# Selective state-space scan with residual, then a dynamically quantized linear layer

A Trainium2 kernel in raw Bass, and a series of changes to it. Each change is traced through the code, then its result is given.

The kernel walks 32 chunks of 512 tokens, each as four tiles of 128 tokens and four blocks of 128 channels, with 16 states per channel. The scalar engine makes the decays in `A`, the tensor engine puts the scaled inputs into the `PB` banks, the vector engine scans each block, and GPSIMD multiplies the result by the C rows. `th` transposes the products back and sums all states and the skip term in the `Y` banks, from which `gather` adds them to `X`. A second normalisation, a per-token quantization and a matmul with the integer weights follow. Each engine has its own queue, filled in the order of `place`, and only counted semaphores order work between engines.

## The inputs

The reference program's inputs, by name, type and shape:

~~~text
L0_attn_x: float32 [8, 2048, 512]
L0_attn_A_log: float32 [512, 16]
L0_attn_D: float32 [512]
L0_attn_x_proj_w: float32 [96, 512]
L0_attn_dt_proj_w: float32 [512, 64]
L0_attn_dt_proj_b: float32 [512]
L0_ffn_weight_q: int8 [512, 512]
L0_ffn_weight_scale: float32 [512]
L0_ffn_bias: float32 [512]
~~~

## The kernel

This version passes the check below. Parts that the changes do not touch are left out, as marked.

~~~python
import concourse.bass as bass
from concourse import mybir
from contextlib import ExitStack
PERIOD = 1000
PLACES = {
        "act_b": (-254, -225, -223, -180, -180, -169, -139, -106, -105, -62, -29, 24, 33, 33, 72, 72, 108,
        108, 146, 157, 241, 241, 241, 241, 252, 361, 367, 382, 382, 385, 401, 518, 554, 554, 554, 555, 564,
        565, 582, 590, 675, 700),
        "add_b": (1370,),
        "add_c": (2141,),
        "aggr0": (-1134,),
        "amax": (1155,),
        "ascale": (1263,),
        "b_c": (-452,),
        "bc_out": (-478,),
        "bias_p": (20000, 20001, 20002, 20003),
        "carry": (32, 51, 110, 154, 208, 294, 329, 354, 528, 560, 594, 645, 663, 754, 829, 932),
        "centre": (1370, 1370, 1371, 1380),
        "d_t": (-442, -407, -375, -369),
        "decay": (-186, -185, -149, -113, -61, -58, -33, -7, -6, 30, 37, 37, 37, 37, 62, 62, 62, 109, 129,
        139, 142, 142, 142, 142, 180, 197, 197, 197, 222, 222, 222, 280, 280, 284, 299, 303, 347, 347, 414,
        470, 472, 509, 515, 515, 520, 530, 530, 537, 600, 633, 635, 635, 662, 662, 662, 662, 662, 662, 662,
# ... lines 23 to 79 left out
FIRST = {
# ... lines 81 to 152 left out
LAST = {
# ... lines 154 to 196 left out
def build(nc, cs, dg, b4, x, a_log, d_skip, wxp, wdt, dt_b, wq, ws, bias, out):
# ... lines 198 to 202 left out
    ALU = mybir.AluOpType
    ACT = mybir.ActivationFunctionType
    B, LB, D, NS = x.shape[0], 2048, 512, 16
    L = 512
    T = L // 128
    KB = D // 128
    NCH = B * LB // L
    CPB = LB // L
    END = NCH - 1
    MAGIC = 12582912.0
    NX = 4
    ROWS = {2: 4, 5: 4, 8: 4, 11: 4, 14: 4, 15: 2}
    DIAG = tuple(ROWS)
    SCALED = tuple(n for n in range(NS) if ROWS.get(n, 0) < T)
    BYACT = tuple((n, j) for n in SCALED for j in range(ROWS.get(n, 0), T))
    NPB = 3
    NXP = 1
    NXA = T - NXP
    NB, NDG = len(SCALED), len(DIAG)
    W = NDG * T * 128
    NA, ND, NG, NR = 7, 3, 2, 4
    xf = x.rearrange("b l d -> (b l) d")
    of = out.rearrange("b l d -> (b l) d")
    AX = mybir.AxisListType
    ctx = ExitStack()
    with ctx:
        def sb(name, shape, dt=fp32):
            return ctx.enter_context(nc.sbuf_tensor(name, shape, dt))
        def ps(name, shape, dt=fp32):
            return ctx.enter_context(nc.psum_tensor(name, shape, dt))
        def sem(name):
            return ctx.enter_context(nc.semaphore(name))
        X = [sb(f"X{i}", [128, T, D]) for i in range(NX)]
        XN = [sb(f"XN{i}", [128, T, D]) for i in range(2)]
        DEL = [sb(f"DEL{i}", [128, KB, L]) for i in range(2)]
        CB = sb("CB", [128, 4 * NG, L])
        XT = sb("XT", [128, KB, L])
        XP = sb("XP", [97, L])
        BC = [sb(f"BC{i}", [128, T, NS]) for i in range(2)]
        A = [sb(f"A{i}", [128, KB, L]) for i in range(NA)]
        DB = [sb(f"DB{i}", [128, T, D]) for i in range(ND)]
        DG = sb("DG", [128, NR, T, 128])
        CAR = sb("CAR", [128, NS, KB])
        C = sb("C", [128, T, D])
        QT = sb("QT", [128, T, KB, 128], bf16)
        ST = sb("ST", [128, T, 6])
        MV = sb("MV", [128, T, 2])
        SX = sb("SX", [128, 3, T])
        SM = sb("SM", [128, 4, T])
        PW = sb("PW", [128, 4, T])
        RO = sb("RO", [128, 4, T])
        AM = sb("AM", [128, 4, T])
        ones = sb("ones", [128, 128])
        eps = sb("eps", [128, 2])
        idf = sb("idf", [128, 128])
        wqb = sb("wqb", [128, KB, D], bf16)
        wxs = sb("wxs", [128, KB, 96])
        wds = sb("wds", [97, D])
        al = sb("al", [128, KB, NS])
        ae = sb("ae", [128, KB, NS])
        an = sb("an", [128, KB, NS])
        dd = sb("dd", [128, KB, 128])
        dks = sb("dks", [128, KB])
        wsb = sb("wsb", [128, D])
        bib = sb("bib", [128, D])
        one = sb("one", [1, 128], bf16)
        big = sb("big", [1, D], bf16)
        CQ = C[:, 0:T // 2, :].rearrange("p t d -> p (t d)").bitcast(int16)
        CT = C[:, T // 2:T, :].rearrange("p t d -> p (t d)").bitcast(int16).rearrange("p (b r) -> p b r", r=128)
        PB = [ps(f"PB{i}", [128, L]) for i in range(NPB)]
        Y = [ps(f"Y{i}", [128, D]) for i in range(T)]
        PM = ps("PM", [128, 512])
        s_w = sem("s_w")
        s_w2 = sem("s_w2")
        s_w3 = sem("s_w3")
        s_xl = [sem(f"s_xl{i}") for i in range(NX)]
        s_x0 = [sem(f"s_x0{j}") for j in range(T)]
        s_id = sem("s_id")
        s_one = sem("s_one")
        s_zero = sem("s_zero")
        s_zd = [sem(f"s_zd{i}") for i in range(2)]
        s_ae = sem("s_ae")
        s_an = sem("s_an")
        s_wb = sem("s_wb")
        s_db = sem("s_db")
        s_car = sem("s_car")
# ... lines 289 to 295 left out
        s_dy = sem("s_dy")
        s_y = sem("s_y")
        s_exp = sem("s_exp")
        s_tb = sem("s_tb")
        s_th = sem("s_th")
        s_scan = sem("s_scan")
        s_bn = sem("s_bn")
# ... lines 303 to 337 left out
        s_tr = sem("s_tr")
        s_qe = sem("s_qe")
        s_mm = sem("s_mm")
        s_o = sem("s_o")
        s_xb = sem("s_xb")
        s_fp = sem("s_fp")
        s_fv = sem("s_fv")
        s_end = sem("s_end")
        s_oa = sem("s_oa")
        s_op = sem("s_op")
        s_b4 = sem("s_b4")
        s_xo = [sem(f"s_xo{i}") for i in range(2)]
        s_ab = [sem(f"s_ab{i}") for i in range(2)]
        s_ac = [sem(f"s_ac{i}") for i in range(2)]
        block = ctx.enter_context(nc.Block())
        def bank(p, i):
            return PM if p else Y[i]
        def bank_q(p, j):
            return PM if p < END else Y[j]
        def place(name, i, p):
            if p == 0 and i < len(FIRST.get(name, ())):
                return FIRST[name][i]
            if p == END and name in LAST:
                return PERIOD * p + LAST[name][i]
            return PERIOD * p + PLACES[name][i]
        def run(**tasks):
            for _, name, i, p in sorted((place(name, i, p), name, i, p) for name in tasks
                                        for i in range(len(PLACES[name])) for p in range(NCH)):
                tasks[name](p, i)
        def car_done(s):
            full, k = divmod(s + 1, NS)
            return (full - full // CPB) * NS + (k if full % CPB != CPB - 1 else 0)
        def scaled(s):
            full, k = divmod(s + 1, NS)
            return full * NB + len([n for n in SCALED if n < k])
        def loaded(p):
            return 16 * (p // NX + (1 if p % NX else 0))
        def rows(p):
            return XN[(p + 1) % 2] if p == END else C
        def diag_unit(e):
            return NS * (e // NDG) + DIAG[e % NDG]
        def scaled_unit(m):
            return NS * (m // NB) + SCALED[m % NB]
        @block.sync
        def _(sp):
            def load(p):
                i = p % NX
                if p >= NX:
                    sp.wait_ge(s_xo[(p - NX) % 2], 16 * ((p - NX) // 2 + 1))
                    sp.wait_ge(s_c, T * (p - NX + 1))
                sp.dma_start(X[i][:, :, :], xf[p * L:(p + 1) * L, :].rearrange("(t p) d -> p t d", p=128))\
                  .then_inc(s_xl[i], 16)
            def later(p):
                if p >= 2:
                    load(p)
            def store_c(p):
                sp.wait_ge(s_xpe, p + 1)
                if p >= 2:
                    for q in range(4 * p - 4 - NG, 4 * p - 4):
                        sp.wait_ge(s_cb[q % NG], 16 * (q // NG + 1))
                sp.dma_start(cs[p % 2], XP[80:96, :]).then_inc(s_cs, 16)
            def load_c(p, q):
                sp.wait_ge(s_cs, 16 * (p + 1))
                i = 4 * p + q
                if i >= NG:
                    sp.wait_ge(s_mul, 4 * (i - NG) + 4)
                sp.dma_start(CB[:, 4 * (i % NG):4 * (i % NG) + 4, :],
                             cs[p % 2, 4 * q:4 * q + 4, :].partition_broadcast(128)).then_inc(s_cb[i % NG], 16)
            def store_g(p):
                sp.wait_ge(s_bce, p + 1)
                if p <= 1:
                    sp.wait_ge(s_zd[p], 16)
                if p >= 2:
                    for e in range(NDG * (p - 2), NDG * (p - 1)):
                        sp.wait_ge(s_dgl[e % NR], 16 * (e // NR + 1))
                diagonals = dg[p % 2, 0:128 * (W + 1)].rearrange("(p w) -> p w", w=W + 1)[:, 0:W]\
                    .rearrange("p (n j c) -> p n j c", n=NDG, c=128)
                for d, n in enumerate(DIAG):
                    sp.dma_start(diagonals[:, d, :, 0], BC[p % 2][:, :, n], allow_slow_non_contiguous=True)\
                      .then_inc(s_dgs, 16)
            def load_g(p, d):
                e = NDG * p + d
                sp.wait_ge(s_dgs, 16 * NDG * (p + 1))
                if e >= NR:
                    sp.wait_ge(s_tb, 4 * diag_unit(e - NR) + 4)
                elif e == NR - 1:
                    sp.wait_ge(s_zd[1], 16)
                sp.dma_start(DG[:, e % NR, :, :],
                             dg[p % 2, 0:128 * W].rearrange("(p n j c) -> p n j c", p=128, n=NDG, c=128)[:, d, :, :])\
                  .then_inc(s_dgl[e % NR], 16)
            def put_x(p):
                if p == END:
                    return
                sp.wait_ge(s_y, T * (p + 1))
                sp.dma_start(of[p * L:(p + 1) * L, :].rearrange("(t p) d -> p t d", p=128), X[p % NX][:, :, :])\
                  .then_inc(s_xo[p % 2], 16)
            def turn(p):
                if p == END:
                    return
                sp.wait_ge(s_c, T * (p + 1))
                sp.dma_start_transpose(CT, CQ).then_inc(s_tr, 16)
            def blank(i, r):
                sp.dma_start(dg[i, 0:128 * W].rearrange("(p n w) -> p n w", p=128, n=NDG),
                             DG[:, r, :, :].rearrange("p j c -> p (j c)").unsqueeze(1).broadcast_to([128, NDG, T * 128]))\
                  .then_inc(s_zd[i], 16)
# ... lines 443 to 452 left out
            def late(p, i):
                if p:
                    return
                if i == 1:
                    blank(1, NR - 1)
# ... lines 458 to 467 left out
            def put_last(p, j):
                if p == END:
                    sp.wait_ge(s_fp if j < 2 else s_fv, j % 2 + 1)
                    sp.dma_start(of[p * L + j * 128:p * L + (j + 1) * 128, :], rows(p)[:, j, :]).then_inc(s_end, 16)
            run(put_last=put_last, late=late, turn=lambda p, i: turn(p), load=lambda p, i: later(p), store_c=lambda p, i: store_c(p), load_c=load_c,
                store_g=lambda p, i: store_g(p), load_g=load_g, put_x=lambda p, i: put_x(p))
# ... lines 474 to 480 left out
        def _(gp):
# ... lines 482 to 493 left out
            gp.wait_ge(s_one, 1)
            gp.affine_select(out=idf[:, :], in_=ones[:, :], compare_op=ALU.is_equal, fill=0.0,
                             base=0, pattern=[[-1, 128]], channel_multiplier=1).then_inc(s_id, 1)
            def shift0(p):
                gp.wait_ge(s_rs, p + 1)
                if p >= 1:
                    gp.wait_ge(s_xn, NXA * p)
                gp.tensor_tensor(SM[:, 3, :], SM[:, 2, :], SM[:, 1, :], ALU.mult).then_inc(s_sh, 1)
            def xn_p(p, i):
                j = NXA + i
                if i == 0:
                    gp.wait_ge(s_sh, p + 1)
                    if p >= 2:
                        gp.wait_ge(s_tb, 4 * NS * (p - 1))
                gp.tensor_scalar(XN[p % 2][:, j, :], X[p % NX][:, j, :], SM[:, 2, j:j + 1], SM[:, 3, j:j + 1],
                                 ALU.mult, ALU.add).then_inc(s_xnp, 1)
                if p == 0 and i == NXP - 1:
                    skip()
            def skip():
                gp.wait_ge(s_ae, 1)
                gp.tensor_scalar(an[:, :, :], ae[:, :, :], -1.0, 1.0, ALU.mult, ALU.mult).then_inc(s_an, 1)
                gp.wait_ge(s_id, 1)
                gp.wait_ge(s_w, 80)
                for g in range(KB):
                    gp.tensor_scalar(dd[:, g, :], idf[:, :], dks[:, g:g + 1], 1.0, ALU.mult, ALU.mult).then_inc(s_dd, 1)
            def ascale(p):
                if p >= 1:
                    gp.wait_ge(s_st, p)
                gp.wait_ge(s_ir, p + 1)
                gp.tensor_tensor(PW[:, 3, :], PW[:, 1, :], RO[:, 3, :], ALU.mult).then_inc(s_qu, 1)
                gp.wait_ge(s_qu, p + 1)
                gp.tensor_tensor(RO[:, 1, :], PW[:, 3, :], RO[:, 2, :], ALU.add).then_inc(s_as, 1)
                gp.wait_ge(s_as, p + 1)
                gp.wait_ge(s_pv, p + 1)
                gp.tensor_tensor(AM[:, 0, :], RO[:, 0, :], RO[:, 1, :], ALU.mult).then_inc(s_z, 1)
                gp.wait_ge(s_z, p + 1)
                if p >= 1:
                    gp.wait_ge(s_oa, T * p)
                gp.tensor_scalar(AM[:, 1, :], AM[:, 0, :], 2e-6 * D, 1.0 / (254.0 * D), ALU.max, ALU.mult).then_inc(s_zm, 1)
            def step(p):
                if p == END:
                    gp.wait_ge(s_st, p)
                gp.wait_ge(s_k, p + 1)
                gp.tensor_tensor(AM[:, 3, :], AM[:, 2, :], RO[:, 0, :], ALU.mult).then_inc(s_st, 1)
            def times_c(k, n):
                s = NS * k + n
                if s == NS * NCH - 1:
                    gp.wait_ge(s_cb[s // 4 % NG], 16 * (s // 4 // NG + 1))
                    for g in range(KB):
                        gp.wait_ge(s_scan, 4 * s + g + 1)
                        gp.tensor_tensor(A[s % NA][:, g, :], A[s % NA][:, g, :], CB[:, s % (4 * NG), :],
                                         ALU.mult).then_inc(s_mg, 1)
                    return
                if k % CPB != CPB - 1:
# ... lines 548 to 551 left out
                gp.tensor_tensor(A[s % NA][:, :, :], A[s % NA][:, :, :],
                                 CB[:, s % (4 * NG), :].unsqueeze(1).broadcast_to([128, KB, L]), ALU.mult).then_inc(s_mul, 1)
            def centre(p, j):
                if p == END:
                    return
                if j == 0:
                    gp.wait_ge(s_st, p + 1)
                    gp.wait_ge(s_nm, p + 1)
                gp.tensor_scalar(CQ[:, j * D:(j + 1) * D], X[p % NX][:, j, :], SX[:, 1, j:j + 1], AM[:, 3, j:j + 1],
                                 ALU.add, ALU.mult).then_inc(s_c, 1)
            def scale_p(p):
                if p == END:
                    return
                gp.wait_ge(s_oa, T * (p + 1))
                gp.wait_ge(s_w3, 32)
                gp.tensor_tensor(C[:, :, :], C[:, :, :], wsb[:, :].unsqueeze(1).broadcast_to([128, T, D]), ALU.mult)\
                  .then_inc(s_op, 1)
            def add_b(p):
                if p == END:
                    return
                if p == 0:
                    gp.wait_ge(s_b4, 16)
                gp.wait_ge(s_xo[p % 2], 16 * (p // 2 + 1))
                gp.dma_start(of[p * L:(p + 1) * L, :].rearrange("(p t) d -> p (t d)", p=128),
                             b4.rearrange("t d -> (t d)").partition_broadcast(128), accum_op=ALU.add).then_inc(s_ab[p % 2], 16)
            def add_c(p):
                if p == END:
                    return
                gp.wait_ge(s_op, p + 1)
                gp.wait_ge(s_ab[p % 2], 16 * (p // 2 + 1))
                gp.dma_start(of[p * L:(p + 1) * L, :].rearrange("(t p) d -> p t d", p=128), C[:, :, :],
                             accum_op=ALU.add).then_inc(s_ac[p % 2], 16)
            def bias_p(p, j):
                if p == END:
                    gp.wait_ge(s_cl, T)
                    gp.wait_ge(s_w3, 32)
                    gp.tensor_tensor(X[p % NX][:, j, :], X[p % NX][:, j, :], bib[:, :], ALU.add).then_inc(s_xb, 1)
            def last_p(p, j):
                if p == END:
                    gp.wait_ge(s_o, j + 1)
                    gp.wait_ge(s_xb, j + 1)
                    gp.tensor_tensor(rows(p)[:, j, :], rows(p)[:, j, :], X[p % NX][:, j, :], ALU.add).then_inc(s_fp, 1)
            run(bias_p=bias_p, last_p=last_p, shift0=lambda p, i: shift0(p), xn_p=xn_p, ascale=lambda p, i: ascale(p), step=lambda p, i: step(p), centre=centre,
                times_c=times_c, scale_p=lambda p, i: scale_p(p), add_b=lambda p, i: add_b(p), add_c=lambda p, i: add_c(p))
        @block.scalar
        def _(act):
            act.preload_act_table_set("natural_log_exp_and_others")
            def decay(k, i):
                n, g = divmod(i, KB)
                s = NS * k + n
                if n == 0:
                    act.wait_ge(s_del, KB * k + g + 1)
                    if k == 0:
                        act.wait_ge(s_an, 1)
                if g == 0 and s >= NA:
                    act.wait_ge(s_th, 4 * (s - NA + 1))
                act.activation(A[s % NA][:, g, :], DEL[k % 2][:, g, :], ACT.Exp, scale=an[:, g, n:n + 1])\
                   .then_inc(s_exp, 1)
            def carry(k, n):
                s = NS * k + n
                if k % CPB != CPB - 1:
                    act.wait_ge(s_scan, 4 * (s + 1))
                    act.activation(CAR[:, n, :], A[s % NA][:, :, L - 1], ACT.Copy).then_inc(s_car, 1)
            def act_b(k, i):
                n, j = BYACT[i]
# ... lines 617 to 621 left out
                if j == ROWS.get(n, 0):
                    if m >= ND:
                        act.wait_ge(s_tb, 4 * scaled_unit(m - ND) + 4)
                i = act.activation(DB[m % ND][:, j, :], XN[k % 2][:, j, :], ACT.Copy, scale=BC[k % 2][:, j, n:n + 1])
                if j == T - 1:
                    i.then_inc(s_db, 1)
            def log0(p):
                act.wait_ge(s_ag, T * (p + 1))
                if p == 0:
                    act.wait_ge(s_one, 3)
                else:
                    act.wait_ge(s_sh, p)
                act.activation(SM[:, 0, :], MV[:, :, 1], ACT.Ln, bias=eps[:, 0:1]).then_inc(s_ep, 1)
                act.activation(SM[:, 1, :], MV[:, :, 0], ACT.Copy, scale=-1.0).then_inc(s_ep, 1)
            def rstd0(p):
                act.wait_ge(s_ep, 2 * p + 2)
                if p >= 1:
                    act.wait_ge(s_xn, NXA * p)
                    act.wait_ge(s_xnp, NXP * p)
                act.activation(SM[:, 2, :], SM[:, 0, :], ACT.Exp, scale=-0.5).then_inc(s_rs, 1)
            def square(p, j):
                act.wait_ge(s_y, T * p + j + 1)
                if j == 0:
                    act.wait_ge(s_wb, 2)
                    if p == END:
                        act.wait_ge(s_tb, 4 * NS * p)
                    elif p >= 1:
                        act.wait_ge(s_ac[(p - 1) % 2], 16 * ((p - 1) // 2 + 1))
                        act.wait_ge(s_pv, p)
                act.activation(rows(p)[:, j, :], X[p % NX][:, j, :], ACT.Square, bias=SX[:, 0, j:j + 1], scale=-float(D),
                               accum_out=SX[:, 2, j:j + 1]).then_inc(s_sq, 1)
            def var1(p):
                act.wait_ge(s_sq, T * (p + 1))
                if p >= 1:
                    act.wait_ge(s_c, T * p)
                    act.wait_ge(s_st, p)
                act.activation(PW[:, 0, :], SX[:, 2, :], ACT.Ln, bias=eps[:, 0:1], scale=1.0 / D ** 3).then_inc(s_lv, 1)
                act.activation(SX[:, 1, :], SX[:, 0, :], ACT.Copy, scale=-1.0 / D).then_inc(s_nm, 1)
                act.wait_ge(s_lv, p + 1)
                act.activation(RO[:, 0, :], PW[:, 0, :], ACT.Exp, scale=-0.5).then_inc(s_pv, 1)
            def root(p):
                act.wait_ge(s_am, p + (T if p == END else 1))
                if p >= 1:
                    act.wait_ge(s_as, p)
                act.activation(PW[:, 2, :], PW[:, 1, :], ACT.Ln, bias=eps[:, 1:2]).then_inc(s_la, 1)
                act.wait_ge(s_la, p + 1)
                act.activation(RO[:, 2, :], PW[:, 2, :], ACT.Exp, scale=0.5).then_inc(s_ro, 1)
            def xn(p, j):
                if j == 0:
                    act.wait_ge(s_sh, p + 1)
                    if p >= 2:
                        act.wait_ge(s_tb, 4 * NS * (p - 1))
                act.activation(XN[p % 2][:, j, :], X[p % NX][:, j, :], ACT.Identity, bias=SM[:, 3, j:j + 1],
                               scale=SM[:, 2, j:j + 1]).then_inc(s_xn, 1)
                if p == 0 and j == NXA - 1:
                    act.wait_ge(s_w, 80)
                    act.activation(ae[:, :, :], al[:, :, :], ACT.Exp).then_inc(s_ae, 1)
            def xt_out(p, g):
                n = KB * p + g
                if p > 0 or g % 2 == 0:
                    act.wait_ge(s_xt, n + 1)
                    if g == 0 and p >= 1:
                        act.wait_ge(s_dy, T * p)
                    act.activation(XT[:, g, :], bank(p, g)[:, :], ACT.Copy).then_inc(s_xe, 1)
                if p == 0 and g == KB - 1:
                    act.preload_act_table_set("softplus")
            def xp_out(p):
                act.wait_ge(s_xp, p + 1)
                if p >= 1:
                    act.wait_ge(s_dt, KB * p)
                    act.wait_ge(s_cs, 16 * p)
                act.activation(XP[0:96, :], PM[0:96, :], ACT.Copy).then_inc(s_xpe, 1)
            def bc_out(p):
                act.wait_ge(s_bct, p + 1)
                if p >= 2:
                    act.wait_ge(s_dgs, 16 * NDG * (p - 1))
                act.activation(BC[p % 2][:, :, :], PM[:, :].rearrange("p (t e) -> p t e", t=T)[:, :, 64:80],
                               ACT.Copy).then_inc(s_bce, 1)
            def delta(p, g):
                act.wait_ge(s_dt, KB * p + g + 1)
                if g == 0 and p >= 2:
                    act.wait_ge(s_exp, 4 * NS * (p - 1))
                    act.wait_ge(s_dlt, T * (p - 1))
                act.activation(DEL[p % 2][:, g, :], bank(p, g)[:, :], ACT.Softplus).then_inc(s_del, 1)
                if g == KB - 1:
                    act.preload_act_table_set("natural_log_exp_and_others")
            def scale_a(p, j):
                if p == END:
                    return
                act.wait_ge(s_mm, T * p + j + 1)
                act.wait_ge(s_k, p + 1)
                act.activation(C[:, j, :], bank_q(p, j)[:, :], ACT.Copy, scale=AM[:, 1, j:j + 1]).then_inc(s_oa, 1)
# ... lines 714 to 732 left out
        def _(pe):
            pe.wait_ge(s_id, 1)
            for i in range(40):
                pe.transpose(PM[:, 0:128], idf[:, :], idf[:, :])
            def tb(k, i):
                n, g = divmod(i, KB)
                s = NS * k + n
                if g == 0:
                    if n in DIAG:
                        pe.wait_ge(s_du, T * (k + 1))
                        e = NDG * k + DIAG.index(n)
                        pe.wait_ge(s_dgl[e % NR], 16 * (e // NR + 1))
                    if n in SCALED:
                        pe.wait_ge(s_db, scaled(s))
                u = 4 * s + g
                if u >= NPB:
                    pe.wait_ge(s_scan, u - NPB + 1)
                for j in range(T):
                    if j < ROWS.get(n, 0):
                        i = pe.matmul(PB[u % NPB][:, j * 128:(j + 1) * 128], XN[k % 2][:, j, g * 128:(g + 1) * 128],
                                      DG[:, (NDG * k + DIAG.index(n)) % NR, j, :], start=True, stop=True)
                    else:
                        i = pe.transpose(PB[u % NPB][:, j * 128:(j + 1) * 128],
                                         DB[(scaled(s) - 1) % ND][:, j, g * 128:(g + 1) * 128], idf[:, :])
                i.then_inc(s_tb, 1)
            def th(k, i):
                n, j = divmod(i, T)
                s = NS * k + n
                if j == 0:
                    if s == NS * NCH - 1:
                        pe.wait_ge(s_mg, KB)
                    else:
                        pe.wait_ge(s_mul, s + 1)
                if n == 0:
                    if k >= 1:
                        pe.wait_ge(s_y, T * (k - 1) + j + 1)
                    else:
                        pe.wait_ge(s_dd, KB)
                    for g in range(KB):
                        i = pe.matmul(Y[j][:, g * 128:(g + 1) * 128], XT[:, g, j * 128:(j + 1) * 128], dd[:, g, :],
                                      start=(g == 0), stop=False, skip_group_check=True)
                    i.then_inc(s_dy, 1)
                for g in range(KB):
                    i = pe.matmul(Y[j][:, g * 128:(g + 1) * 128], A[s % NA][:, g, j * 128:(j + 1) * 128], idf[:, :],
                                  is_transpose=True, start=False, stop=(n == NS - 1), skip_group_check=True)
                i.then_inc(s_th, 1)
            def idle(p, i):
                if p == END:
                    if i == 0:
                        pe.wait_ge(s_y, T * NCH)
                        pe.wait_ge(s_oa, T * END)
                    elif i == 1:
                        pe.wait_ge(s_sq, T * NCH)
                    elif i == 2:
                        pe.wait_ge(s_as, NCH)
                    else:
                        pe.wait_ge(s_k, NCH)
                    for _ in range((16, 22, 12, 6)[i]):
                        pe.transpose(PM[:, 0:128], idf[:, :], idf[:, :])
            def warm(p, i):
                if p == 0:
                    if i == 0:
                        pe.wait_ge(s_bce, 1)
                    for _ in range(8):
                        pe.transpose(PM[:, 0:128], idf[:, :], idf[:, :])
            def x_t(p, g):
                if g == 0:
                    pe.wait_ge(s_xn, NXA * (p + 1))
                    pe.wait_ge(s_xnp, NXP * (p + 1))
                    if p >= 1:
                        pe.wait_ge(s_du, T * p)
                    if p >= 3:
                        pe.wait_ge(s_oa, T * (p - 2))
                elif p:
                    pe.wait_ge(s_xe, KB * p + g - 2)
                for j in range(T):
                    i = pe.transpose(bank(p, g)[:, j * 128:(j + 1) * 128], XN[p % 2][:, j, g * 128:(g + 1) * 128],
                                     idf[:, :])
                i.then_inc(s_xt, 1)
            def x_p(p, g):
                if p == 0:
                    pe.wait_ge(s_xd if g % 2 else s_xe, g // 2 + 1)
                    pe.wait_ge(s_w, 80)
                elif g == 0:
                    pe.wait_ge(s_xe, KB * (p + 1) - 2)
                i = pe.matmul(PM[0:96, :], wxs[:, g, :], XT[:, g, :], start=(g == 0), stop=(g == KB - 1))
                if g == KB - 1:
                    i.then_inc(s_xp, 1)
            def b_c(p):
                pe.wait_ge(s_xpe, p + 1)
                for j in range(T):
                    i = pe.transpose(PM[:, j * 128:j * 128 + 96], XP[0:96, j * 128:(j + 1) * 128], idf[0:96, 0:96])
                i.then_inc(s_bct, 1)
            def d_t(p, g):
                if g == 0:
                    if p == 0:
                        pe.wait_ge(s_xpe, 1)
                        pe.wait_ge(s_one, 5)
                    else:
                        pe.wait_ge(s_bce, p + 1)
                elif p:
                    pe.wait_ge(s_del, KB * p + g)
                pe.matmul(bank(p, g)[:, :], wds[:, g * 128:(g + 1) * 128], XP[:, :], start=True, stop=True)\
                  .then_inc(s_dt, 1)
            def dl_t(p, j):
                if j == 0:
                    pe.wait_ge(s_del, KB * (p + 1))
                elif p:
                    pe.wait_ge(s_du, T * p + j)
                for g in range(KB):
                    i = pe.transpose(bank(p, j)[:, g * 128:(g + 1) * 128], DEL[p % 2][:, g, j * 128:(j + 1) * 128],
                                     idf[:, :])
                i.then_inc(s_dlt, 1)
            def q_t(p, j):
                if p < END:
                    return
                pe.wait_ge(s_cl, j + 1)
                if j == 0:
                    pe.wait_ge(s_big, 2)
                    pe.wait_ge(s_du, T * NCH)
                    pe.wait_ge(s_oa, T * p)
                pe.matmul(Y[j][:, :], one[:, :], big[:, :], start=True, stop=False, skip_group_check=True)
                for g in range(KB):
                    i = pe.matmul(Y[j][:, g * 128:(g + 1) * 128], rows(p)[:, j, g * 128:(g + 1) * 128], idf[:, :],
                                  is_transpose=True, start=False, stop=(g == KB - 1), skip_group_check=True)
                i.then_inc(s_qt, 1)
            def q_mm(p, j):
# ... lines 860 to 876 left out
        def _(dve):
            def weights(p, h):
                if p:
                    return
                dve.wait_ge(s_w2, 16 * (h + 1))
                low = C[:, :, :].rearrange("p t d -> p (t d)").bitcast(int32)\
                    .rearrange("p (k o two) -> p k o two", k=2, two=2)[:, :, :, 0]
                dve.tensor_copy(wqb[:, 2 * h:2 * h + 2, :], low).then_inc(s_wb, 1)
            def xt_d(p, i):
                if p == 0:
                    g = 2 * i + 1
                    dve.wait_ge(s_xt, g + 1)
                    dve.tensor_copy(XT[:, g, :], bank(p, g)[:, :]).then_inc(s_xd, 1)
            def scan(k, i):
                n, g = divmod(i, KB)
                s = NS * k + n
                dve.wait_ge(s_exp, 4 * s + g + 1)
                dve.wait_ge(s_tb, 4 * s + g + 1)
                init = 0.0
                if k % CPB:
                    if g == 0:
                        dve.wait_ge(s_car, car_done(s - NS))
                    init = CAR[:, n, g:g + 1]
                dve.tensor_tensor_scan(A[s % NA][:, g, :], A[s % NA][:, g, :], PB[(4 * s + g) % NPB][:, :], init,
                                       ALU.mult, ALU.add).then_inc(s_scan, 1)
            def gather(p, j):
                dve.wait_ge(s_th, 4 * NS * (p + 1) - 3 + j)
                if j == 0 and p >= 1:
                    dve.wait_ge(s_sq, T * p)
                    dve.wait_ge(s_nm, p)
                dve.scalar_tensor_tensor(X[p % NX][:, j, :], Y[j][:, :], 1.0, X[p % NX][:, j, :], ALU.mult, ALU.add,
                                         accum_out=SX[:, 0, j:j + 1]).then_inc(s_y, 1)
            def stats(p, j):
                n = T * p + j
                if p == 0:
                    dve.wait_ge(s_x0[j], 16)
                elif j == 0:
                    dve.wait_ge(s_xl[p % NX], loaded(p))
                    dve.wait_ge(s_ag, T * p)
                dve.bn_stats(ST[:, j, :], X[p % NX][:, j, :]).then_inc(s_bn, 1)
            def aggr(p):
                dve.wait_ge(s_bn, T * (p + 1))
                if p >= 1:
                    dve.wait_ge(s_ep, 2 * p)
                for i in range(T):
                    dve.bn_aggr(MV[:, i, :], ST[:, i, :]).then_inc(s_ag, 1)
            def du(p, j):
                n = T * p + j
                dve.wait_ge(s_dlt, n + 1)
                dve.tensor_tensor(XN[p % 2][:, j, :], bank(p, j)[:, :], XN[p % 2][:, j, :], ALU.mult).then_inc(s_du, 1)
            def amax(p):
                if p >= 1:
                    dve.wait_ge(s_as, p)
                if p == END:
                    for j in range(T):
                        dve.wait_ge(s_sq, T * p + j + 1)
                        dve.tensor_reduce(PW[:, 1, j:j + 1], rows(p)[:, j, :], AX.X, ALU.max).then_inc(s_am, 1)
                else:
                    dve.wait_ge(s_sq, T * (p + 1))
                    dve.tensor_reduce(PW[:, 1, :], C[:, :, :], AX.X, ALU.max).then_inc(s_am, 1)
            def inv(p):
                dve.wait_ge(s_ro, p + 1)
                if p >= 1:
                    dve.wait_ge(s_qu, p)
                dve.reciprocal(RO[:, 3, :], RO[:, 2, :]).then_inc(s_ir, 1)
            def scales(p):
                dve.wait_ge(s_zm, p + 1)
                if p >= 1:
                    dve.wait_ge(s_st, p)
                dve.reciprocal(AM[:, 2, :], AM[:, 1, :]).then_inc(s_k, 1)
            def last_q(p, j):
                if p == END:
                    dve.wait_ge(s_st, p + 1)
                    dve.wait_ge(s_nm, p + 1)
                    dve.tensor_scalar(rows(p)[:, j, :], X[p % NX][:, j, :], SX[:, 1, j:j + 1], AM[:, 3, j:j + 1],
                                      ALU.add, ALU.mult).then_inc(s_cl, 1)
            def scale_out(p, j):
                n = T * p + j
                if p < END:
                    return
                dve.wait_ge(s_mm, n + 1)
                dve.scalar_tensor_tensor(rows(p)[:, j, :], bank_q(p, j)[:, :], AM[:, 1, j:j + 1], wsb[:, :],
                                         ALU.mult, ALU.mult).then_inc(s_o, 1)
            def last_v(p, i):
                j = i + 2
                if p == END:
                    dve.wait_ge(s_o, j + 1)
                    dve.wait_ge(s_xb, j + 1)
                    dve.tensor_tensor(rows(p)[:, j, :], rows(p)[:, j, :], X[p % NX][:, j, :], ALU.add).then_inc(s_fv, 1)
            run(last_v=last_v, xt_d=xt_d, stats0=stats, aggr0=lambda p, i: aggr(p), gather=gather, du=du, amax=lambda p, i: amax(p),
                scale_out=scale_out, inv=lambda p, i: inv(p), scales=lambda p, i: scales(p),
                weights=weights, last_q=last_q, scan=scan)
_INS = ["x", "a_log", "d_skip", "wxp", "wdt", "dt_b", "wq", "ws", "bias"]
def kernel(L0_attn_x, L0_attn_A_log, L0_attn_D, L0_attn_x_proj_w, L0_attn_dt_proj_w, L0_attn_dt_proj_b,
           L0_ffn_weight_q, L0_ffn_weight_scale, L0_ffn_bias):
    import numpy as _np
    import concourse.bacc as _bacc
    from concourse import mybir as _mybir
    from concourse.bass_utils import run_bass_kernel_spmd as _run
    nc = _bacc.Bacc("TRN2", target_bir_lowering=False, num_devices=1)
    host = [L0_attn_x, L0_attn_A_log, _np.asarray(L0_attn_D).reshape(4, 128).T, _np.asarray(L0_attn_x_proj_w).T, _np.asarray(L0_attn_dt_proj_w).T,
            _np.asarray(L0_attn_dt_proj_b).reshape(1, 512), _np.asarray(L0_ffn_weight_q).T, L0_ffn_weight_scale, L0_ffn_bias]
    arrays, args = {}, []
    for name, a in zip(_INS, host):
        a = _np.ascontiguousarray(a)
        if a.dtype.kind in "iu":
            a = a.astype(_np.int64)
        arrays[f"in_{name}"] = a
        args.append(nc.dram_tensor(f"in_{name}", a.shape, _mybir.dt.from_np(a.dtype), kind="ExternalInput").ap())
    o = nc.dram_tensor("out_0", (8, 2048, 512), _mybir.dt.float32, kind="ExternalOutput").ap()
    cs = nc.dram_tensor("c_rows", (2, 16, 512), _mybir.dt.float32).ap()
    dg = nc.dram_tensor("b_diag", (2, 128 * 3073), _mybir.dt.float32).ap()
    b4 = nc.dram_tensor("bias_rows", (4, 512), _mybir.dt.float32).ap()
    build(nc, cs, dg, b4, *args, o)
    r = _run(nc, [arrays], core_ids=[0])
    return r.results[0]["out_0"]
~~~

## The check

Each version is built for the chip and then run in the instruction-level simulator with its race detector on. The run must end, and the outputs must be finite and agree with the reference within bounds. A version can fail by a data race (a PSUM bank conflict among them), a semaphore race, a deadlock, NaN or inf, wrong values, a read of memory that it has not written, or a refusal by the build. The simulator fills memory that was never written with NaN and refuses most reads of bytes that still belong to an earlier tile.

## Change 1, to the kernel above

This one passes the check and is taken as given; a later change starts from it.

~~~diff
--- before.py
+++ after.py
@@ -765,7 +765,7 @@
                         pe.wait_ge(s_mul, s + 1)
                 if n == 0:
                     if k >= 1:
-                        pe.wait_ge(s_y, T * (k - 1) + j + 1)
+                        pe.wait_ge(s_y, T * (k - 1) + 2 * (j // 2) + 2)
                     else:
                         pe.wait_ge(s_dd, KB)
                     for g in range(KB):
~~~

## Change 2, to the kernel above

~~~diff
--- before.py
+++ after.py
@@ -772,10 +772,17 @@
                         i = pe.matmul(Y[j][:, g * 128:(g + 1) * 128], XT[:, g, j * 128:(j + 1) * 128], dd[:, g, :],
                                       start=(g == 0), stop=False, skip_group_check=True)
                     i.then_inc(s_dy, 1)
+                if j % 2 == 0:
+                    return
                 for g in range(KB):
-                    i = pe.matmul(Y[j][:, g * 128:(g + 1) * 128], A[s % NA][:, g, j * 128:(j + 1) * 128], idf[:, :],
-                                  is_transpose=True, start=False, stop=(n == NS - 1), skip_group_check=True)
-                i.then_inc(s_th, 1)
+                    for h in range(2):
+                        for r in range(2):
+                            c = j - 1 + (r + h) % 2
+                            i = pe.matmul(Y[c][:, g * 128 + 64 * r:g * 128 + 64 * r + 64],
+                                          A[s % NA][64 * r:64 * r + 64, g, c * 128:(c + 1) * 128],
+                                          idf[64 * r:64 * r + 64, 64 * r:64 * r + 64],
+                                          is_transpose=True, start=False, stop=(n == NS - 1), skip_group_check=True)
+                i.then_inc(s_th, 2)
             def idle(p, i):
                 if p == END:
                     if i == 0:
~~~

In `th`, the transposes of two tiles are issued together at odd `j`, each split into two 64-partition halves that alternate between the pair's `Y` banks, and `s_th` rises by 2. Two things are to be checked: whether every `s_th` count that `gather` and `decay` wait for covers the work they depend on, and whether matmuls on different row halves never write one `Y` bank at once.

At odd `j` one call issues the transposes of tiles `j - 1` and `j`, then `i.then_inc(s_th, 2)`. For a chunk's last state the count becomes 64(p + 1) - 2 after tiles 0 and 1, and 64(p + 1) after tiles 2 and 3. `gather` asks for 64(p + 1) - 3 + j, so each pair is released by its own step. `decay` asks for a multiple of 4, a whole state. Matmuls complete in program order, so the counts cover their work.

With `c = j - 1 + (r + h) % 2` and j = 1, each `g` issues rows 0-63 into `Y[0]`, rows 64-127 into `Y[1]`, rows 0-63 into `Y[1]`, and rows 64-127 into `Y[0]`.

The second and third are neighbours on different row tiles, and both write `Y[1]` on all 128 partitions with no wait between them. Their separate columns do not help: the Trainium skill, PSUM — Partial Sum Buffer, says different row tiles may not access one bank at the same time and leaves the synchronisation to software. The two writes race.

Verdict: it fails with a data race.

Result: the version failed with a data race.

~~~text
PsumBankConflict: PSUM bank conflict (core 0): PE WRITE(Y1) and the earlier PE WRITE(Y1) both use PSUM bank 4, partitions 0-31, and nothing orders them: the earlier instruction is PE instruction #250 and engine PE is only synchronized with PE instructions through #228. PSUM collision: two Tensor Engine matmuls from different row tiles (stationary operands at SBUF partitions 64 and 0, tiling mode 64x128) write the same PSUM bank quadrant (partitions 0-127 and 0-127) without ordering. The PE array runs different row tiles of one tiling mode concurrently; on trn2 this is NRT error 1004 (PSUM_COLLISION) at 4 or more fp32 columns per matmul and silently wrong sums at 1-2 columns. Order the two with a semaphore wait, or put them on different banks. (neuron-cc's scheduler fences such pairs, in a pass concourse does not run; Tile serializes the accesses to each PSUM bank.)
[cut]
~~~

## Change 3, on top of change 1

~~~diff
--- before.py
+++ after.py
@@ -270,7 +270,8 @@
         CQ = C[:, 0:T // 2, :].rearrange("p t d -> p (t d)").bitcast(int16)
         CT = C[:, T // 2:T, :].rearrange("p t d -> p (t d)").bitcast(int16).rearrange("p (b r) -> p b r", r=128)
         PB = [ps(f"PB{i}", [128, L]) for i in range(NPB)]
-        Y = [ps(f"Y{i}", [128, D]) for i in range(T)]
+        YR = ps("YR", [128, T // 2, 2, D])
+        Y = [YR[:, i // 2, i % 2, :] for i in range(T)]
         PM = ps("PM", [128, 512])
         s_w = sem("s_w")
         s_w2 = sem("s_w2")
@@ -350,6 +351,8 @@
         s_ab = [sem(f"s_ab{i}") for i in range(2)]
         s_ac = [sem(f"s_ac{i}") for i in range(2)]
         block = ctx.enter_context(nc.Block())
+        def chan(rows, g):
+            return rows.rearrange("p (m g) -> p m g", g=KB)[:, :, g]
         def bank(p, i):
             return PM if p else Y[i]
         def bank_q(p, j):
@@ -749,15 +752,18 @@
                     pe.wait_ge(s_scan, u - NPB + 1)
                 for j in range(T):
                     if j < ROWS.get(n, 0):
-                        i = pe.matmul(PB[u % NPB][:, j * 128:(j + 1) * 128], XN[k % 2][:, j, g * 128:(g + 1) * 128],
+                        i = pe.matmul(PB[u % NPB][:, j * 128:(j + 1) * 128], chan(XN[k % 2][:, j, :], g),
                                       DG[:, (NDG * k + DIAG.index(n)) % NR, j, :], start=True, stop=True)
                     else:
                         i = pe.transpose(PB[u % NPB][:, j * 128:(j + 1) * 128],
-                                         DB[(scaled(s) - 1) % ND][:, j, g * 128:(g + 1) * 128], idf[:, :])
+                                         chan(DB[(scaled(s) - 1) % ND][:, j, :], g), idf[:, :])
                 i.then_inc(s_tb, 1)
             def th(k, i):
                 n, j = divmod(i, T)
                 s = NS * k + n
+                at = [[chan(YR[:, j // 2, r, (j % 2) * 256:(j % 2) * 256 + 256], g) for r in range(2)]
+                      for g in range(KB)]
+                half = [slice(64 * r, 64 * r + 64) for r in range(2)]
                 if j == 0:
                     if s == NS * NCH - 1:
                         pe.wait_ge(s_mg, KB)
@@ -769,12 +775,14 @@
                     else:
                         pe.wait_ge(s_dd, KB)
                     for g in range(KB):
-                        i = pe.matmul(Y[j][:, g * 128:(g + 1) * 128], XT[:, g, j * 128:(j + 1) * 128], dd[:, g, :],
-                                      start=(g == 0), stop=False, skip_group_check=True)
+                        for r in range(2):
+                            i = pe.matmul(at[g][r], XT[half[r], g, j * 128:(j + 1) * 128], dd[half[r], g, half[r]],
+                                          start=(g == 0 and j % 2 == 0), stop=False, skip_group_check=True)
                     i.then_inc(s_dy, 1)
                 for g in range(KB):
-                    i = pe.matmul(Y[j][:, g * 128:(g + 1) * 128], A[s % NA][:, g, j * 128:(j + 1) * 128], idf[:, :],
-                                  is_transpose=True, start=False, stop=(n == NS - 1), skip_group_check=True)
+                    for r in range(2):
+                        i = pe.matmul(at[g][r], A[s % NA][half[r], g, j * 128:(j + 1) * 128], idf[half[r], half[r]],
+                                      is_transpose=True, start=False, stop=(n == NS - 1), skip_group_check=True)
                 i.then_inc(s_th, 1)
             def idle(p, i):
                 if p == END:
@@ -806,7 +814,7 @@
                 elif p:
                     pe.wait_ge(s_xe, KB * p + g - 2)
                 for j in range(T):
-                    i = pe.transpose(bank(p, g)[:, j * 128:(j + 1) * 128], XN[p % 2][:, j, g * 128:(g + 1) * 128],
+                    i = pe.transpose(bank(p, g)[:, j * 128:(j + 1) * 128], chan(XN[p % 2][:, j, :], g),
                                      idf[:, :])
                 i.then_inc(s_xt, 1)
             def x_p(p, g):
@@ -840,7 +848,7 @@
                 elif p:
                     pe.wait_ge(s_du, T * p + j)
                 for g in range(KB):
-                    i = pe.transpose(bank(p, j)[:, g * 128:(g + 1) * 128], DEL[p % 2][:, g, j * 128:(j + 1) * 128],
+                    i = pe.transpose(chan(bank(p, j)[:, :], g), DEL[p % 2][:, g, j * 128:(j + 1) * 128],
                                      idf[:, :])
                 i.then_inc(s_dlt, 1)
             def q_t(p, j):
@@ -900,11 +908,13 @@
                 dve.tensor_tensor_scan(A[s % NA][:, g, :], A[s % NA][:, g, :], PB[(4 * s + g) % NPB][:, :], init,
                                        ALU.mult, ALU.add).then_inc(s_scan, 1)
             def gather(p, j):
-                dve.wait_ge(s_th, 4 * NS * (p + 1) - 3 + j)
+                dve.wait_ge(s_th, 4 * NS * (p + 1) - 3 + (j | 1))
                 if j == 0 and p >= 1:
                     dve.wait_ge(s_sq, T * p)
                     dve.wait_ge(s_nm, p)
-                dve.scalar_tensor_tensor(X[p % NX][:, j, :], Y[j][:, :], 1.0, X[p % NX][:, j, :], ALU.mult, ALU.add,
+                rows_x = X[p % NX][:, j, :].rearrange("p (r c) -> p r c", r=2)
+                sums = YR[:, j // 2, :, (j % 2) * 256:(j % 2) * 256 + 256]
+                dve.scalar_tensor_tensor(rows_x, sums, 1.0, rows_x, ALU.mult, ALU.add,
                                          accum_out=SX[:, 0, j:j + 1]).then_inc(s_y, 1)
             def stats(p, j):
                 n = T * p + j
@@ -974,8 +984,10 @@
     from concourse import mybir as _mybir
     from concourse.bass_utils import run_bass_kernel_spmd as _run
     nc = _bacc.Bacc("TRN2", target_bir_lowering=False, num_devices=1)
-    host = [L0_attn_x, L0_attn_A_log, _np.asarray(L0_attn_D).reshape(4, 128).T, _np.asarray(L0_attn_x_proj_w).T, _np.asarray(L0_attn_dt_proj_w).T,
-            _np.asarray(L0_attn_dt_proj_b).reshape(1, 512), _np.asarray(L0_ffn_weight_q).T, L0_ffn_weight_scale, L0_ffn_bias]
+    order = _np.arange(512).reshape(128, 4).T.reshape(512)
+    host = [L0_attn_x, _np.asarray(L0_attn_A_log)[order], _np.asarray(L0_attn_D)[order].reshape(4, 128).T,
+            _np.asarray(L0_attn_x_proj_w).T[order], _np.asarray(L0_attn_dt_proj_w).T[:, order],
+            _np.asarray(L0_attn_dt_proj_b)[order].reshape(1, 512), _np.asarray(L0_ffn_weight_q).T, L0_ffn_weight_scale, L0_ffn_bias]
     arrays, args = {}, []
     for name, a in zip(_INS, host):
         a = _np.ascontiguousarray(a)
~~~

Channels are regrouped with stride `KB` through `chan` and a reordered host input, and `th` splits each matmul into two 64-partition halves that write the two banks of a pair in `YR`. Two things are to be checked: whether `chan`, `order` and `gather` give every element one consistent channel, and whether `start` on even `j` alone opens the sums of both tiles in both banks.

`order[128 * g + m]` is 4m + g, and the host permutes every channel-indexed scan parameter by it, while `x` keeps its natural order. `chan` picks columns 4m + g, so partition m of `XT` and `PB` holds that same channel, and `dl_t` returns `DEL` to the natural column that `du` multiplies. `th` sends partition 64r + m to column 4m + g of the tile's 256 in bank `r`, which is channel 256r + 4m + g. `gather` views `X` as two runs of 256, so its channels agree.

For even `j`, `g == 0` issues `start=True` for r = 0 and r = 1, once in each bank. The Trainium skill, PSUM — Partial Sum Buffer, states that this clears the written bits of the whole 2 KiB bank. The other blocks and the odd tile then overwrite clear columns, and the transposes add.

Each row half keeps to one bank. `(j | 1)` holds `gather` until both tiles are summed; the odd call for n = 15 carries no wait of its own. The next chunk's `th` waits for both gathers.

Verdict: it passes the check.

Result: the version passed the check.

## Change 4, on top of change 3

~~~diff
--- before.py
+++ after.py
@@ -848,7 +848,7 @@
                 elif p:
                     pe.wait_ge(s_du, T * p + j)
                 for g in range(KB):
-                    i = pe.transpose(chan(bank(p, j)[:, :], g), DEL[p % 2][:, g, j * 128:(j + 1) * 128],
+                    i = pe.transpose(bank(p, j)[:, g * 128:(g + 1) * 128], DEL[p % 2][:, g, j * 128:(j + 1) * 128],
                                      idf[:, :])
                 i.then_inc(s_dlt, 1)
             def q_t(p, j):
~~~

In `dl_t`, the transposes of `DEL` write contiguous blocks of 128 columns of `bank(p, j)` again, in place of the strided `chan` views. Two things are to be checked: whether all 512 columns of `bank(p, j)` are written before `s_dlt` rises, and whether each column of `bank(p, j)` holds the same channel as the column of `XN` that `du` multiplies by it.

The loop in `dl_t` takes `g` from 0 to 3, and each transpose writes 128 columns starting at 128g, so the four fill columns 0 to 511 of `bank(p, j)`. `i.then_inc(s_dlt, 1)` sits on the fourth. Matmuls complete in program order and `du` waits for `n + 1`, so the whole tile is written when it is read.

`d_t` makes block `g` of `DEL` from `wds[:, g * 128:(g + 1) * 128]`. The host permutes those columns by `order`, whose entry 128g + m is 4m + g, so partition m holds channel 4m + g. The transpose now places it in column 128g + m. `du` multiplies by `XN`, which `xn` and `xn_p` fill column for column from `X`, so column 128g + m there is channel 128g + m.

The two agree only where 3m = 127g, at columns 0 and 511. Column 1 of `XN`, for one, is multiplied by the step of channel 4. `tb` feeds these products to the scan, so 510 of 512 channels carry a wrong input and the output values are wrong.

Verdict: it gives wrong values.

Result: the version gave wrong values.

~~~text
output 0 (8, 2048, 512): relative error 9.592e-01 (under 2e-2 is asked for); farthest at (3, 2029, 304): -83.2373046875 for 12.305281639099121
~~~

## Change 5, on top of change 3

~~~diff
--- before.py
+++ after.py
@@ -771,7 +771,7 @@
                         pe.wait_ge(s_mul, s + 1)
                 if n == 0:
                     if k >= 1:
-                        pe.wait_ge(s_y, T * (k - 1) + 2 * (j // 2) + 2)
+                        pe.wait_ge(s_y, T * (k - 1) + j + 1)
                     else:
                         pe.wait_ge(s_dd, KB)
                     for g in range(KB):
~~~

In `th`, the wait before a chunk's first matmuls goes back to the `s_y` count of tile `j` alone, while `YR` keeps each tile spread over a pair of banks. Two things are to be checked: whether `gather` of the previous chunk has finished with both banks before `th` writes either, and whether the columns of a tile not yet gathered keep their sums through the even tile's `start=True`.

`YR` gives a pair of tiles two banks, and `sums` takes 256 columns from each: tile 0 reads columns 0-255 of both, and tile 1 reads columns 256-511 of both. Each `gather` raises `s_y` by one. For k = 1 and j = 0, `th` waits for `s_y` at 1, which tile 0 of chunk 0 alone provides. The wait on `s_mul` counts products from `times_c` and names no `gather`. The first matmul, into `at[0][0]`, then writes the pair's first bank on all 128 partitions while `gather` of tile 1 may still be reading it.

The even tile's `start=True` clears only written bits, not data, and its matmuls write columns 0-255. Tile 1's sums in columns 256-511 stay in place until its own call, which waits for `s_y` at 2. The stored values survive the start.

The access itself does not. A tensor-engine write and a vector-engine read of one bank in the same quadrants collide even at disjoint columns, and no semaphore separates them. Tiles 2 and 3 have the same gap. This is a data race.

Verdict: it fails with a data race.

Result: the version failed with a data race.

~~~text
PsumBankConflict: PSUM bank conflict (core 0): PE WRITE(YR) and the earlier DVE READ(YR) both use PSUM bank 3, partitions 0-31, and nothing orders them: the earlier instruction is DVE instruction #116 and engine PE is only synchronized with DVE instructions through #115. Two engines may not access one 2048-byte PSUM bank within the same 32-partition quadrant at the same time, reads included and whether or not their bytes overlap (here partitions 0-127 on DVE and 0-127 on PE): the bank is one single-ported RAM per partition and the hardware does not arbitrate. On trn2 the NEFF runs to completion and NRT reports TRAINIUM_NC_ERROR_TYPE_PSUM_COLLISION (NRT_EXEC_COMPLETED_WITH_ERR, code 1004), a colliding read can return corrupted data and a colliding Activation or DVE write is mostly dropped; measured for every pairing of a PE write, an Activation read or write and a DVE read or write in one block, clean across quadrants and across banks. Order the two with a semaphore wait, or put them on different banks. (neuron-cc's scheduler fences such pairs, in a pass concourse does not run; Tile serializes the accesses to each PSUM bank.)
[cut]
~~~

## Change 6, on top of change 3

~~~diff
--- before.py
+++ after.py
@@ -908,7 +908,7 @@
                 dve.tensor_tensor_scan(A[s % NA][:, g, :], A[s % NA][:, g, :], PB[(4 * s + g) % NPB][:, :], init,
                                        ALU.mult, ALU.add).then_inc(s_scan, 1)
             def gather(p, j):
-                dve.wait_ge(s_th, 4 * NS * (p + 1) - 3 + (j | 1))
+                dve.wait_ge(s_th, 4 * NS * (p + 1) - 3 + j)
                 if j == 0 and p >= 1:
                     dve.wait_ge(s_sq, T * p)
                     dve.wait_ge(s_nm, p)
~~~

In `gather`, the wait on `s_th` goes back to the count of tile `j` alone, while each tile of `YR` still spans the two banks of its pair. Two things are to be checked: whether every column that `gather` reads holds its final sum at that count, and whether `th` writes neither bank of `YR[:, j // 2]` while `gather` reads them.

In `th`, `at` places tile `j` at columns `(j % 2) * 256` onward of both banks of `YR[:, j // 2]`. Tile 0 of chunk 0 thus owns columns 0-255 of two banks, and its skip matmuls and 16 states of transposes are complete when `s_th` reaches 61. `gather` with j = 0 waits for exactly 64 - 3 = 61. Every column it reads holds its final sum.

The call for n = 15 and j = 1 has no wait: the `s_mul` wait belongs to `j == 0` and the `s_y` wait to `n == 0`. It issues eight matmuls, four `g` times two `r`, into columns 256-511 of the same two banks, and `s_th` becomes 62 only after the last. At 61, `gather` may start reading both banks while these writes run.

Disjoint columns give no protection. The Trainium skill, PSUM — Partial Sum Buffer, reports a collision for a tensor-engine write against a vector-engine read in one bank and quadrant, whichever bytes they touch. Tiles 2 and 3 repeat the pattern at 63. The read and the writes race.

Verdict: it fails with a data race.

Result: the version failed with a data race.

~~~text
PsumBankConflict: PSUM bank conflict (core 0): DVE READ(YR) and the earlier PE WRITE(YR) both use PSUM bank 3, partitions 0-31, and nothing orders them: the earlier instruction is PE instruction #1063 and engine DVE is only synchronized with PE instructions through #1056. Two engines may not access one 2048-byte PSUM bank within the same 32-partition quadrant at the same time, reads included and whether or not their bytes overlap (here partitions 0-127 on PE and 0-127 on DVE): the bank is one single-ported RAM per partition and the hardware does not arbitrate. On trn2 the NEFF runs to completion and NRT reports TRAINIUM_NC_ERROR_TYPE_PSUM_COLLISION (NRT_EXEC_COMPLETED_WITH_ERR, code 1004), a colliding read can return corrupted data and a colliding Activation or DVE write is mostly dropped; measured for every pairing of a PE write, an Activation read or write and a DVE read or write in one block, clean across quadrants and across banks. Order the two with a semaphore wait, or put them on different banks. (neuron-cc's scheduler fences such pairs, in a pass concourse does not run; Tile serializes the accesses to each PSUM bank.)
[cut]
~~~
